# A change to a kernel

A Trainium2 kernel in raw Bass. Each change is traced through the code before it is run; then its result is given, and at the end why.

## The inputs

The reference program's inputs, by name, type and shape:

~~~text
x: float32 [50000, 256]
src: int32 [12500]
dst: int32 [12500]
L0_gnn_W: float32 [256, 8, 32]
L0_gnn_att_src: float32 [8, 32]
L0_gnn_att_dst: float32 [8, 32]
L0_gnn_bias: float32 [256]
L1_gnn_thetas: float32 [3, 256, 256]
L1_gnn_phis: float32 [3, 256, 256]
L1_gnn_gammas: float32 [3, 256]
L1_gnn_betas: float32 [3, 256]
~~~

## The kernel

This version passes the check below. Parts that the changes do not touch are left out, as marked.

~~~python
from contextlib import ExitStack
import struct
import concourse.bass as bass
from concourse import mybir
from concourse.alu_op_type import AluOpType as ALU
ACT = mybir.ActivationFunctionType
AX = mybir.AxisListType
F32 = mybir.dt.float32
I32 = mybir.dt.int32
P = 128
N = 50000
E = 12500
D = 256
H = 8
HD = D // H
L = 3
G = 4
SUP = G * P
NS = -(-E // SUP)
EP = NS * SUP
NC = EP // P
EPS = 1e-5
# ... lines 23 to 37 left out
assert NB * BQ == EP
PR = 10
# ... lines 40 to 45 stand in the diff
assert ROOT * ROOT == D
def gnn(nc, x, src, dst, w, att_src, att_dst, bias, theta_t, phi_t, gammas, betas, out):
    ctx = ExitStack()
    with ctx:
        def sem(name):
            return ctx.enter_context(nc.semaphore(name))
        def sb(name, shape, dt=F32):
            return ctx.enter_context(nc.sbuf_tensor(name, shape, dt))
        same_dram = nc.dram_tensor("same", (EP,), F32).ap()
        next_dram = nc.dram_tensor("next_same", (EP,), F32).ap()
        neg_dram = nc.dram_tensor("not_same", (EP,), F32).ap()
        end_dram = nc.dram_tensor("last_of", (EP,), F32).ap()
# ... lines 58 to 61 left out
        x1_dram = nc.dram_tensor("x1", (N, D), F32).ap()
        x1s_dram = nc.dram_tensor("x1_src", (EP, D), F32).ap()
        agg_dram = [nc.dram_tensor(f"agg{l}", (EP, D), F32).ap() for l in range(L - 1)]
        big = sb("big", [P, NS * 2 * SUP])
        ARENA = 21504
        arena = sb("arena", [P, ARENA])
        def part_of(lo, n, rows=P):
            assert lo + n <= ARENA
            return arena[0:rows, lo:lo + n]
# ... lines 71 to 76 left out
        rbias = sb("rbias", [P, D])
# ... lines 78 to 81 left out
        eps_b = sb("eps_b", [P, 1])
        idx = sb("idx", [P, 6, NC], I32)
        slot_of_pos = sb("slot_of_pos", [P, NC], I32)
        slot = sb("slot", [P, NC], I32)
        D_DST, S_SRC, D_SRC, S_DST, D_END, S_END = range(6)
        ps = ctx.enter_context(nc.psum_tensor("ps", [P, 8, 512], F32))
        bank = [ps[:, i, :] for i in range(8)]
        rbias_ps = bank[7][:, 2 * P:2 * P + D]
# ... lines 90 to 96 left out
        s_params = sem("params")
        s_bias = sem("bias")
# ... lines 99 to 105 left out
        s_masks = sem("masks")
# ... lines 107 to 109 left out
        s_idx = sem("idx")
# ... lines 111 to 114 left out
        s_slot_put = sem("slot_put")
        s_slot_got = sem("slot_got")
# ... lines 117 to 122 stand in the diff
        s_pre_std = sem("pre_std")
        s_pre_newton = sem("pre_newton")
# ... lines 125 to 131 stand in the diff
        s_logits = sem("logits")
        s_score = sem("score")
# ... lines 134 to 156 left out
        s_x1_newton = sem("x1_newton")
        s_x1_shift = sem("x1_shift")
# ... lines 159 to 165 stand in the diff
        s_conv_kept = sem("conv_kept")
        s_near_kept = sem("near_kept")
        s_far_got = [sem(f"far_got_{b}") for b in range(3)]
        s_far_done = sem("far_done")
        s_near_done = sem("near_done")
        s_conv_scan = sem("conv_scan")
        s_conv_summed = sem("conv_summed")
        s_conv_ends = sem("conv_ends")
# ... lines 174 to 192 left out
        s_first = sem("first")
# ... lines 194 to 221 left out
        att = part_of(LISTS + 1161, 512).rearrange("p (a f) -> p a f", a=2)
        watt = part_of(LISTS + 1673, 256)
# ... lines 224 to 229 stand in the diff
        inv = sb("inv", [P, PRE_RING, PR])
        step = sb("step", [P, PR])
        shift = sb("shift", [P, PRE_RING, PR])
        score = sb("score", [H, 2, SUP])
        h_big = big[:, :].rearrange("p (t j q) -> p t j q", t=NS, j=2)
        x1_big = big[:, :].rearrange("p (t g f) -> p t g f", t=NS, g=G)
# ... lines 236 to 253 left out
        RC = 3
        conv_in = part_of(0, 6144).rearrange("p (b a g f) -> p b a g f", b=RC, a=2, g=G)
        far_t = part_of(6144, 2048).rearrange("p (b j q) -> p b j q", b=2, j=2)
        near_t = part_of(8192, 2048).rearrange("p (b j q) -> p b j q", b=2, j=2)
        agg_rows = part_of(10240, 2048).rearrange("p (b g f) -> p b g f", b=2, g=G)
        runmax = part_of(12288, 2048).rearrange("p (b j q) -> p b j q", b=2, j=2)
        sq = part_of(15360, 512)
        thp = part_of(18432, 3072).rearrange("p (l a k f) -> p l a k f", l=L, a=2, k=2)
        mask = part_of(15872, 1024).rearrange("p (b q) -> p b q", b=2)
        mask_n = part_of(16896, 1024).rearrange("p (b q) -> p b q", b=2)
# ... lines 264 to 266 left out
        bn_scale = sb("bn_scale", [P, 2])
        bn_shift = sb("bn_shift", [P, 2])
# ... lines 269 to 278 left out
        msq = sb("msq", [P, DENSE_RING, PR])
        mean_w = sb("mean_w", [P, P])
        node_end = part_of(LISTS + 2000, (PG + 1) * NS, 1).rearrange("p (g t) -> p g t", t=NS)
        tile_first = sb("tile_first", [1, NS])
        tiles_f = sb("tiles_f", [1, PG + 1])
        tiles_needed = sb("tiles_needed", [1, PG + 1], I32)
        def in_steps(stages, count):
            for s in range(count + max(lag for lag, _ in stages)):
# ... lines 287 to 292 stand in the diff
            return slice(g * P * PR, (g + 1) * P * PR), P, PR
        def setup_pool(pl):
# ... lines 295 to 300 left out
            def flip(k, period, lo, hi):
                pl.memset(signs[:, k, :].rearrange("p (a b) -> p a b", b=period)[:, :, lo:hi], -1.0).then_inc(s_signs, 1)
# ... lines 303 to 309 left out
            pl.memset(mean_w[:, :], 1.0 / D).then_inc(s_const, 1)
            pl.iota(node_end.bitcast(I32), pattern=[[P * PR, PG + 1], [0, NS]], base=P * PR, channel_multiplier=0).then_inc(s_const, 1)
# ... lines 312 to 328 left out
        def setup_sync(sp):
            for k, ids in enumerate((dst, src)):
                sp.dma_start(ids_i[0:IDP, k, :], ids[0:E].rearrange("(p q) -> p q", q=IDC)).then_inc(s_ids, 16)
            sp.dma_start(rbias[:, :], bias.partition_broadcast(P)).then_inc(s_bias, 16)
            sp.dma_start(w_sb[:, :, :], w.rearrange("(k p) n -> p k n", p=P)).then_inc(s_params, 16)
            sp.dma_start(att[:, 0, :], att_src.partition_broadcast(P)).then_inc(s_params, 16)
            sp.dma_start(att[:, 1, :], att_dst.partition_broadcast(P)).then_inc(s_params, 16)
            with nc.allow_non_contiguous_dma(reason="small"):
                sp.dma_start(bias_t[:, :], bias.rearrange("(j p) -> p j", p=P)).then_inc(s_params, 16)
                for t, a in enumerate((gammas, betas)):
                    sp.dma_start(gb[:, t, :, :], a).then_inc(s_params, 16)
            sp.wait_ge(s_const, CONST)
            sp.dma_start(slot_dram.rearrange("(p r) c -> p (r c)", p=P), slot_fill).then_inc(s_slot_init, 16)
        PARAMS = 6 * 16
        def keys_dve(v):
# ... lines 344 to 358 left out
            s(v.tensor_scalar(ti, ti, 16, None, ALU.logical_shift_left))
# ... lines 360 to 365 stand in the diff
            n = 0
            turns = 0
# ... lines 368 to 370 left out
            def flip_free(k):
                nonlocal n
                a = sort_buf[cur].rearrange("p (l q) -> p l q", l=2)
                v.tensor_tensor(a, a, signs[:, k, :].unsqueeze(1).to_broadcast([P, 2, P]), ALU.mult).then_inc(s_sort, 1)
# ... lines 375 to 381 left out
            def exchange(source, bit):
# ... lines 383 to 386 left out
                v.tensor_tensor(o[:, :, 1, :], a[:, :, 0, :], a[:, :, 1, :], ALU.max).then_inc(s_sort, 1)
# ... lines 388 to 393 stand in the diff
                c = sort_buf[cur].rearrange("p (x t b) -> p x t b", t=2, b=1 << bit)
# ... lines 395 to 404 left out
            for k in range(1, 7):
# ... lines 406 to 411 stand in the diff
            done()
            flip_partition(0)
            for bit in range(6, -1, -1):
# ... lines 415 to 425 stand in the diff
                for bit in range(5, -1, -1):
# ... lines 427 to 546 left out
        def slot_lookup(pl, c, signal):
            pl.indirect_dma_start(slot[:, c:c + 1], None, slot_dram[:, :],
                                  bass.IndirectOffsetOnAxis(ap=idx[:, S_DST, c:c + 1], axis=0)).then_inc(signal, 16)
        def slots_pool(pl):
            pl.wait_ge(s_idx, 3)
            pl.wait_ge(s_slot_init, 16)
            for c in range(NC):
                pl.indirect_dma_start(slot_dram[:, :], bass.IndirectOffsetOnAxis(ap=idx[:, S_END, c:c + 1], axis=0),
                                      slot_of_pos[:, c:c + 1], None, bounds_check=N - 1, oob_is_err=False).then_inc(s_slot_put, 16)
# ... lines 556 to 586 stand in the diff
                m = v.bn_aggr(mv[0:p, e, n, :], stat[0:p, e, n, :])
            m.then_inc(s_pre_mv, 1)
# ... lines 589 to 597 stand in the diff
            b, e = g % PRE_RING, g % 2
            near, off, d = recip_ps[0:p, 0:r], offset_ps[0:p, 0:r], step[0:p, 0:r]
            v.wait_ge(s_pre_std, g + 1)
# ... lines 601 to 612 stand in the diff
            rows, p, r = node_rows(g)
# ... lines 614 to 620 stand in the diff
            pl.wait_ge(s_idx, 3)
            pl.wait_ge(s_first_turned, 1)
            for t in range(NS):
                par = t % 2
# ... lines 625 to 641 stand in the diff
                        m = pe.transpose(bank[n][:, g * P:(g + 1) * P], rows_in[:, t % 2, a, g, j * P:(j + 1) * P], ident[:, :])
                    m.then_inc(s_row_turned, 1)
            def products(t):
                par = t % 2
                pe.wait_ge(s_row_kept, 4 * t + 4)
                if t:
                    pe.wait_ge(s_score, t)
                else:
                    pe.wait_ge(s_first, 2)
                for n in range(4):
                    a, k = n // 2, n % 2
                    m = pe.matmul(bank[4][0:H, :], v_att[:, a, k, :], turned[:, par, a, k, :], start=(n == 0), stop=(n == 3))
                m.then_inc(s_logits, 1)
                for j in range(2):
                    if t:
                        pe.wait_ge(s_h_kept, 2 * t - 1 + j)
                    for k in range(2):
                        m = pe.matmul(bank[5 + j], w_sb[:, k, j * P:(j + 1) * P], turned[:, par, 0, k, :], start=(k == 0), stop=(k == 1))
                    m.then_inc(s_h_done, 1)
            in_steps([(0, turn), (1, products)], NS)
        def gat_keep(a, t):
# ... lines 663 to 666 left out
            for n in range(4):
# ... lines 668 to 673 stand in the diff
        def gat_score(v, t):
            par = t % 2
            v.wait_ge(s_logits, t + 1)
            if t > 1:
# ... lines 678 to 684 stand in the diff
            sp.dma_start(score_dram[:, t * SUP:(t + 1) * SUP], score[:, t % 2, :]).then_inc(s_score_stored[t % 2], 16)
# ... lines 686 to 711 left out
        def soft_scans(v, step_no, fold, gate_s, gate_n, value, first):
            v.tensor_tensor_scan(fw, gate_s, value, first[0], fold, step_no).then_inc(s_soft, 1)
            v.tensor_tensor_scan(bw[:, ::-1], gate_n[:, ::-1], value[:, ::-1], first[1], fold, step_no).then_inc(s_soft, 1)
        def soft_carry_pe(pe, at, rows_before, cols_before):
            pe.wait_ge(s_soft, at + 2)
            pe.transpose(bank[4][0:1, 0:P], fw[:, BQ - 1:BQ], ident[:, :]).then_inc(s_soft_rows, 1)
            pe.transpose(bank[4][0:1, P:2 * P], bw[:, 0:1], ident[:, :]).then_inc(s_soft_rows, 1)
            pe.wait_ge(s_soft, at + 4)
# ... lines 720 to 753 left out
        def soft_sum_3(v):
# ... lines 755 to 761 left out
            v.reciprocal(bw, fw).then_inc(s_soft, 1)
# ... lines 763 to 768 left out
        def msg_load(sp, t):
# ... lines 770 to 775 left out
            sp.dma_start(al[:, b, :], alpha_dram[:, t * SUP:(t + 1) * SUP]).then_inc(s_al_in[b], 16)
            if t >= MR:
                sp.wait_ge(s_num, 2 * (t - MR) + 2)
            sp.dma_start(same_b[:, b, :], same_dram[t * SUP:(t + 1) * SUP].partition_broadcast(P)).then_inc(s_msg_in[b], 16)
            if t >= MR:
                sp.wait_ge(s_x1_sum, t - MR + 1)
            sp.dma_start(xd[:, b, :, :], xd_dram[t * SUP:(t + 1) * SUP, :].rearrange("(g p) f -> p g f", p=P)).then_inc(s_msg_in[b], 16)
        MSG_IN = 2 * 16
        def msg_dve(v):
            v.wait_ge(s_h_kept, 2 * NS)
            def sums(t):
# ... lines 787 to 792 left out
                    v.wait_ge(s_num_turned, t - 1)
# ... lines 794 to 800 stand in the diff
            def rows(t):
                par = t % 2
                v.wait_ge(s_num_turned, t + 1)
                v.scalar_tensor_tensor(x1_big[:, t, :, :], ps[:, 2 * par:2 * par + 2, :].rearrange("p b (s f) -> p (b s) f", f=D), 0.0,
                                       xd[:, t % MR, :, :], ALU.max, ALU.add).then_inc(s_x1_sum, 1)
                v.wait_ge(s_x1_sum, t + 1)
                for n in range(G):
                    m = v.bn_stats(stat1[:, par, n, :], x1_big[:, t, n, :])
# ... lines 809 to 815 left out
            def finish(t):
                par = t % 2
                near, off, d = recip1_ps, offset1_ps, step1[:, :]
# ... lines 819 to 821 left out
                v.reciprocal(near, std1[:, par, :]).then_inc(s_x1_newton, 1)
                v.wait_ge(s_x1_newton, 4 * t + 1)
                v.scalar_tensor_tensor(d, mv1[:, par, :, 1], EPS, near, ALU.add, ALU.mult).then_inc(s_x1_newton, 1)
                v.scalar_tensor_tensor(off, mv1[:, par, :, 0], -1.0, near, ALU.mult, ALU.mult).then_inc(s_x1_newton, 1)
                v.wait_ge(s_x1_newton, 4 * t + 2)
                v.scalar_tensor_tensor(d, d, -0.5, near, ALU.mult, ALU.mult).then_inc(s_x1_newton, 1)
                v.wait_ge(s_x1_newton, 4 * t + 4)
                v.scalar_tensor_tensor(inv1[:, par, :], d, 1.5, near, ALU.add, ALU.mult).then_inc(s_x1_shift, 1)
# ... lines 830 to 851 left out
        def msg_act(a):
            def stds(t):
# ... lines 854 to 857 left out
                a.activation(std1[:, par, :], mv1[:, par, :, 1], ACT.Sqrt, bias=eps_b[:, :]).then_inc(s_x1_std, 1)
            def normed(t):
                par = t % 2
                a.wait_ge(s_x1_shift, 2 * t + 2)
                for n in range(G):
                    o = x1_big[:, t, n, :]
                    m = a.activation(o, o, ACT.Identity, scale=inv1[:, par, n:n + 1], bias=shift1[:, par, n:n + 1])
# ... lines 865 to 872 stand in the diff
                    pl.indirect_dma_start(x1_dram[:, :], bass.IndirectOffsetOnAxis(ap=idx[:, D_END, t * G + g:t * G + g + 1], axis=0),
                                          x1_big[:, t, g, :], None, bounds_check=N - 1, oob_is_err=False).then_inc(s_x1_put, 16)
                if t < 2 * SLOTS_X1:
                    for c in range(2 * t, 2 * t + 2):
                        slot_lookup(pl, SLOTS_SOFT * G + c, s_slot_got)
# ... lines 878 to 882 left out
        def theta_dve(v):
            v.wait_ge(s_theta, 2 * L * 16)
# ... lines 885 to 887 left out
        far_bank = [bank[2], bank[3]]
        near_bank = [bank[4], bank[5]]
        row_bank = [bank[6], bank[7]]
        def half(j, t):
            return h_big[:, t, j, :]
        def turns_before(l, t):
            return 4 * t if l == 0 else 4 * NS + 2 * NS * (l - 1) + 2 * t
        def tiles_before(par, l, t):
            return l * (NS // 2 + 1 - par) + t // 2
        def ring_before(b, l, t):
            return l * len(range(b, NS, RC)) + t // RC
# ... lines 899 to 914 stand in the diff
                sp.sem_inc(s_agg_ready, 1)
            if l == 0:
                for b in range(RC):
                    sp.wait_ge(s_x1s_stored[b], 16 * len(range(b, NS, RC)))
                sp.sem_inc(s_x1s_ready, 1)
        def first_pool(pl):
            for t in range(NS):
                b = t % RC
# ... lines 923 to 932 stand in the diff
                pl.wait_ge(s_x1s_ready, 1)
                pl.wait_ge(s_slot_got, 16 * G * SLOTS_EARLY)
            for t in range(NS):
                b = t % RC
                if l == 1 and SLOTS_EARLY + t < NS:
                    for c in range(G):
                        slot_lookup(pl, (SLOTS_EARLY + t) * G + c, s_slot_late)
                if l == 1 and t == SLOTS_EARLY:
                    pl.wait_ge(s_slot_late, 16 * G * (NS - SLOTS_EARLY))
                pl.wait_ge(s_conv_turned, turns_before(l, max(t - RC + 1, 0)))
                for g in range(G):
                    pl.indirect_dma_start(conv_in[:, b, 1, g, :], None, agg_dram[l - 1][:, :],
                                          bass.IndirectOffsetOnAxis(ap=slot[:, t * G + g:t * G + g + 1], axis=0)).then_inc(s_far_got[b], 16)
        def conv_pe(pe, l):
            if l == 0:
                pe.wait_ge(s_phi, L)
# ... lines 949 to 967 stand in the diff
                    if tl:
                        pe.wait_ge(s_conv_scan, 2 * tl - 1 + j)
# ... lines 970 to 975 stand in the diff
                    else:
                        pe.wait_ge(s_near_kept, 2 * (tl - NS) + 2)
                    if tl:
                        pe.wait_ge(s_conv_ends, 2 * tl - 1 + j)
# ... lines 980 to 985 stand in the diff
                for b in range(2):
                    if tl:
                        pe.wait_ge(s_agg_kept, 2 * tl - 1 + b)
                    for g in range(2 * b, 2 * b + 2):
# ... lines 990 to 995 stand in the diff
                a.wait_ge(s_bn_ready, l)
            def keep(t):
                tl, par = l * NS + t, t % 2
                if t > 1:
                    a.wait_ge(s_far_done, 2 * tl - 2)
                    a.wait_ge(s_near_done, 2 * tl - 2)
                if l == 0:
                    for n in range(4):
# ... lines 1004 to 1019 stand in the diff
                    a.wait_ge(s_conv_ends, 2 * tl + j + 1)
                    if tl or j:
                        a.wait_ge(s_conv_squared, 2 * tl + j)
                    a.activation(sq, half(j, t), ACT.Square, accum_out=part[:, 1, j, t:t + 1]).then_inc(s_conv_squared, 1)
            def keep_rows(t):
                tl, par = l * NS + t, t % 2
                if tl > 1:
                    a.wait_ge(s_agg_stored[par], 16 * tiles_before(par, l, t))
# ... lines 1028 to 1049 stand in the diff
        def norm_dve(v, l):
            v.wait_ge(s_conv_squared, 2 * NS * (l + 1))
# ... lines 1052 to 1072 left out
        def norm_act(a, l):
            a.wait_ge(s_bn_var, l + 1)
            a.activation(bn[:, 3, :], bn[:, 2, :], ACT.Sqrt, bias=eps_b[:, :]).then_inc(s_bn_std, 1)
        def last_state_dve(v):
            v.tensor_scalar(cvec[:, :], bn_shift[:, :], 0.0, None, ALU.max).then_inc(s_c_steps, 1)
# ... lines 1078 to 1083 left out
            v.tensor_copy(c_rows[:, :], bank[6][:, 0:D]).then_inc(s_c_steps, 1)
# ... lines 1085 to 1087 left out
            v.tensor_scalar(cmean[:, 1:2], cmean[:, 0:1], -1.0 / D, None, ALU.mult).then_inc(s_c_steps, 1)
# ... lines 1089 to 1154 left out
        def dense_sync(sp):
            def load(g):
                rows, p, r = node_rows(g)
# ... lines 1158 to 1162 left out
            def store(g):
                rows, p, r = node_rows(g)
                b = g % DENSE_RING
                sp.wait_ge(s_dense_normed, g + 1)
                sp.dma_start(out[rows, :].rearrange("(p r) f -> p r f", r=r), y_tile[0:p, b, 0:r, :]).then_inc(s_dense_stored[b], 16)
# ... lines 1168 to 1170 left out
        def dense_dve(v):
            def add(g):
                rows, p, r = node_rows(g)
# ... lines 1174 to 1176 left out
                v.tensor_tensor(y, y, c_rows[0:p, :].unsqueeze(1).to_broadcast([p, r, D]), ALU.add).then_inc(s_dense_y, 1)
            def normed(g):
                rows, p, r = node_rows(g)
# ... lines 1180 to 1182 left out
                v.reciprocal(i, std[0:p, g % 2, 0:r]).then_inc(s_dense_newton, 1)
# ... lines 1184 to 1186 left out
                v.scalar_tensor_tensor(d, var, EPS, d, ALU.add, ALU.mult).then_inc(s_dense_newton, 1)
# ... lines 1188 to 1195 left out
        def dense_act(a):
            for g in range(PG + 1):
                rows, p, r = node_rows(g)
# ... lines 1199 to 1204 left out
                for n in range(r):
                    m = a.activation(unused[0:p, n, :], y_tile[0:p, b, n, :], ACT.Square, scale=1.0 / ROOT, accum_out=msq[0:p, b, n:n + 1])
                m.then_inc(s_dense_squares, 1)
                a.wait_ge(s_dense_squares, g + 1)
# ... lines 1209 to 1218 stand in the diff
                if s < NS:
                    xd_store(sp, s)
# ... lines 1221 to 1231 left out
        def _(pool):
# ... lines 1233 to 1237 left out
            for l in range(1, L):
                later_pool(pool, l)
            final_pool(pool)
# ... lines 1241 to 1263 stand in the diff
                pre_std(act, g)
                pre_turnover(g)
            msg_act(act)
            for l in range(L):
# ... lines 1268 to 1270 left out
            dense_act(act)
# ... lines 1272 to 1287 stand in the diff
            def one_group():
                nonlocal g
                pre_finish(dve, g - 1)
                pre_stats(dve, g)
# ... lines 1292 to 1353 left out
~~~

## The check

Each version is built for the chip and then run in the instruction-level simulator with its race detector on. The run must end, and the outputs must be finite and agree with the reference within bounds. A version can fail by a data race, a semaphore race, a deadlock, NaN or inf, wrong values, a read of memory that it has not written, or a refusal by the build. The simulator fills memory that was never written with NaN and refuses most reads of bytes that still belong to an earlier tile. The race detector takes semaphore waits and drains, with what follows from them, as order. Queue order serves between TensorE's matmuls and transposes, except in the row-tile case below; on another engine it does not order a compute instruction's write after an earlier compute instruction's read, whatever the distance. It also counts as data races, when nothing orders them, two engines on one PSUM bank and 32-partition quadrant, reads included; two matmuls from different row tiles of one tiling mode into one bank and quadrant; and two Pool instructions in which different Q7 cores both read or both write the same 16 partitions, the cores being counted from each operand's start partition. A wait on an engine's compute instruction covers its earlier compute instructions. Most reads of SBUF or PSUM bytes last written under another tensor's name are refused, padding included.

## Change 1, to the kernel above

~~~diff
--- before.py
+++ after.py
@@ -40,6 +40,8 @@
 PG = N // (P * PR)
 PTAIL = N - PG * P * PR
 PRE_RING = 4
+PRE_SORT = 4
+PRE_BIG = 8
 assert 0 < PTAIL <= P
 DENSE_RING = 4
 ROOT = 16
@@ -117,6 +119,12 @@
         s_slot_late = sem("slot_late")
         s_rbias = sem("rbias")
         s_pre_x = [sem(f"pre_x_{b}") for b in range(PRE_RING)]
+        s_big_x = [sem(f"big_x_{k}") for k in range(2)]
+        s_big_stored = [sem(f"big_stored_{k}") for k in range(PRE_BIG)]
+        s_row_sum = sem("row_sum")
+        s_row_ready = sem("row_ready")
+        s_row_mean = sem("row_mean")
+        s_row_squares = sem("row_squares")
         s_pre_sum = sem("pre_sum")
         s_pre_stat = sem("pre_stat")
         s_pre_mv = sem("pre_mv")
@@ -125,7 +133,8 @@
         s_pre_shift = sem("pre_shift")
         s_pre_normed = sem("pre_normed")
         s_pre_stored = [sem(f"pre_stored_{b}") for b in range(PRE_RING)]
-        s_row_got = [sem("row_got_0"), sem("row_got_1")]
+        s_src_got = [sem("src_got_0"), sem("src_got_1")]
+        s_dst_got = [sem("dst_got_0"), sem("dst_got_1")]
         s_row_turned = sem("row_turned")
         s_row_kept = sem("row_kept")
         s_xd_stored = [sem("xd_stored_0"), sem("xd_stored_1")]
@@ -159,7 +168,7 @@
         s_x1_normed = sem("x1_normed")
         s_x1_put = sem("x1_put")
         s_conv_mask = [sem("conv_mask_0"), sem("conv_mask_1")]
-        s_conv_got = [sem(f"conv_got_{b}") for b in range(3)]
+        s_near_got = [sem(f"near_got_{b}") for b in range(3)]
         s_x1s_stored = [sem(f"x1s_stored_{b}") for b in range(3)]
         s_x1s_ready = sem("x1s_ready")
         s_conv_turned = sem("conv_turned")
@@ -224,6 +233,10 @@
         rows_in = part_of(0, 4096).rearrange("p (b a g f) -> p b a g f", b=2, a=2, g=G)
         turned = part_of(4096, 4096).rearrange("p (b a j q) -> p b a j q", b=2, a=2, j=2)
         pre = part_of(8192, PRE_RING * PR * D).rearrange("p (b r f) -> p b r f", b=PRE_RING, r=PR)
+        row_unused = part_of(4608, PR * D).rearrange("p (r f) -> p r f", r=PR)
+        row_sum = sb("row_sum", [P, PR])
+        row_mean = sb("row_mean", [P, PRE_SORT, PR])
+        row_var = sb("row_var", [P, PRE_SORT, PR])
         stat = sb("stat", [P, 2, PR, 6])
         mv = sb("mv", [P, 2, PR, 2])
         std = sb("std", [P, 2, PR])
@@ -287,6 +300,28 @@
                 for lag, f in stages:
                     if 0 <= s - lag < count:
                         f(s - lag)
+        def in_big(g):
+            return PRE_SORT <= g < PRE_SORT + PRE_BIG
+        def ring_use(g):
+            return g if g < PRE_SORT else g - PRE_BIG
+        def group_at(use):
+            return use if use < PRE_SORT else use + PRE_BIG
+        RING_USES = PG + 1 - PRE_BIG
+        def pre_rows(g):
+            if in_big(g):
+                lo = NS * 2 * SUP - (PRE_SORT + PRE_BIG - g) * PR * D
+                return big[:, lo:lo + PR * D].rearrange("p (r f) -> p r f", r=PR)
+            return pre[:, ring_use(g) % PRE_RING, :, :]
+        def loaded(e, g):
+            if in_big(g):
+                e.wait_ge(s_big_x[(g - PRE_SORT) * 2 // PRE_BIG], 16)
+            else:
+                e.wait_ge(s_pre_x[ring_use(g) % PRE_RING], 16 * (ring_use(g) // PRE_RING + 1))
+        def all_stored(e):
+            for b in range(PRE_RING):
+                e.wait_ge(s_pre_stored[b], 16 * len(range(b, RING_USES, PRE_RING)))
+            for k in range(PRE_BIG):
+                e.wait_ge(s_big_stored[k], 16)
         def node_rows(g):
             if g == PG:
                 return slice(PG * P * PR, N), PTAIL, 1
@@ -360,6 +395,7 @@
             keys = sort_buf[0].bitcast(I32).rearrange("p (k q) -> p k q", k=2)
             for k in range(2):
                 s(v.tensor_tensor(keys[0:IDP, k, 0:IDC], ti[:, k, :], i[:, 1 - k, :], ALU.bitwise_or))
+        ROW_PIECES = {0: (1, 0, 4), 1: (1, 4, 7), 2: (1, 7, 10), 4: (2, 0, 4), 5: (2, 4, 7), 6: (2, 7, 10), 8: (3, 0, 4), 9: (3, 4, 7), 10: (3, 7, 10)}
         turned_keys = [bank[5][:, 0:2 * P], bank[6][:, 0:2 * P]]
         def sort_dve(v):
             v.wait_ge(s_signs, SIGNS)
@@ -388,6 +424,12 @@
                 n += 2
                 cur = 1 - cur
                 done()
+            def beside_turn():
+                if turns in ROW_PIECES:
+                    rows_add(v, *ROW_PIECES[turns])
+                for g, at in enumerate((3, 7, 12)):
+                    if turns == at:
+                        rows_finish(v, g)
             def exchange_turned(source, bit):
                 nonlocal n, cur
                 a = source.rearrange("p (x t b) -> p x t b", t=2, b=1 << bit)
@@ -406,6 +448,8 @@
                 for bit in range(k - 1, -1, -1):
                     exchange(sort_buf[cur], bit)
                 flip_free(2 + k if k < 6 else 8)
+                if k == 5:
+                    rows_add(v, 0, 0, PR)
             v.wait_ge(s_sign_col, 8)
             v.tensor_copy(sign_col[:, :], bank[7][:, 0:8]).then_inc(s_sort, 1)
             n += 1
@@ -415,11 +459,13 @@
                 exchange(sort_buf[cur], bit)
             for k in range(8, 15):
                 flip_partition(k - 7)
+                beside_turn()
                 turns += 1
                 v.wait_ge(s_sort_turned, 2 * turns)
                 exchange_turned(turned_keys[0], k - 8)
                 for bit in range(k - 9, -1, -1):
                     exchange(sort_buf[cur], bit)
+                beside_turn()
                 turns += 1
                 v.wait_ge(s_sort_turned, 2 * turns)
                 exchange_turned(turned_keys[1], 6)
@@ -556,31 +602,84 @@
             pl.wait_ge(s_slot_put, 16 * NC)
             for c in range(SLOTS_SOFT * G):
                 slot_lookup(pl, c, s_slot_got)
-        def pre_load(a, g):
+        def pre_load(a, use):
+            g = group_at(use)
             rows, p, r = node_rows(g)
-            b, u = g % PRE_RING, g // PRE_RING
+            b, u = use % PRE_RING, use // PRE_RING
             if u:
                 a.wait_ge(s_pre_stored[b], 16 * u)
             a.dma_start(pre[0:p, b, 0:r, :], x[rows, :].rearrange("(p r) f -> p r f", r=r)).then_inc(s_pre_x[b], 16)
+        def big_load_sync(sp):
+            n = PRE_BIG // 2
+            for i in range(2):
+                lo = NS * 2 * SUP - (2 - i) * n * PR * D
+                first = (PRE_SORT + i * n) * P * PR
+                sp.dma_start(big[:, lo:lo + n * PR * D].rearrange("p (k q) -> p k q", k=n),
+                             x[first:first + n * P * PR, :].rearrange("(k p r) f -> p k (r f)", p=P, r=PR)).then_inc(s_big_x[i], 16)
         def pre_store(a, g):
             rows, p, r = node_rows(g)
-            b = g % PRE_RING
+            stored = s_big_stored[g - PRE_SORT] if in_big(g) else s_pre_stored[ring_use(g) % PRE_RING]
             a.wait_ge(s_pre_normed, g + 1)
-            a.dma_start(x1_dram[rows, :].rearrange("(p r) f -> p r f", r=r), pre[0:p, b, 0:r, :]).then_inc(s_pre_stored[b], 16)
+            a.dma_start(x1_dram[rows, :].rearrange("(p r) f -> p r f", r=r), pre_rows(g)[0:p, 0:r, :]).then_inc(stored, 16)
+        def row_bias_dve(v):
+            v.wait_ge(s_bias, 16)
+            v.tensor_scalar(rbias[:, :], rbias[:, :], 0.0, None, ALU.max).then_inc(s_rbias, 1)
+            v.wait_ge(s_rbias, 1)
+        def rows_add(v, g, lo, hi):
+            if lo == 0:
+                loaded(v, g)
+            o = pre_rows(g)[:, lo:hi, :]
+            v.tensor_tensor(o, o, rbias[:, :].unsqueeze(1).to_broadcast([P, hi - lo, D]), ALU.add).then_inc(s_row_sum, hi - lo)
+        def rows_sum_act(a, g):
+            if g > 1:
+                a.wait_ge(s_row_squares, g - 1)
+            for n in range(PR):
+                a.wait_ge(s_row_sum, PR * g + n + 1)
+                a.activation(row_unused[:, n, :], pre_rows(g)[:, n, :], ACT.Copy, accum_out=row_sum[:, n:n + 1]).then_inc(s_row_ready, 1)
+            a.wait_ge(s_row_ready, PR * (g + 1))
+            a.activation(row_mean[:, g, :], row_sum[:, :], ACT.Copy, scale=-1.0 / D).then_inc(s_row_mean, 1)
+        def rows_square_act(a, g):
+            a.wait_ge(s_row_mean, g + 1)
+            for n in range(PR):
+                m = a.activation(row_unused[:, n, :], pre_rows(g)[:, n, :], ACT.Square, bias=row_mean[:, g, n:n + 1],
+                                 accum_out=row_var[:, g, n:n + 1])
+            m.then_inc(s_row_squares, 1)
+            a.wait_ge(s_row_squares, g + 1)
+            if g > 1:
+                a.wait_ge(s_pre_newton, 5 * (g - 1))
+            a.activation(std[:, g % 2, :], row_var[:, g, :], ACT.Sqrt, scale=1.0 / D, bias=eps_b[:, :]).then_inc(s_pre_std, 1)
+        def rows_finish(v, g):
+            d, i = step[:, :], inv[:, g % PRE_RING, :]
+            v.wait_ge(s_pre_std, g + 1)
+            v.reciprocal(i, std[:, g % 2, :]).then_inc(s_pre_newton, 1)
+            v.tensor_scalar(d, row_var[:, g, :], 1.0 / D, EPS, ALU.mult, ALU.add).then_inc(s_pre_newton, 1)
+            v.wait_ge(s_pre_newton, 5 * g + 2)
+            v.tensor_tensor(d, d, i, ALU.mult).then_inc(s_pre_newton, 1)
+            v.wait_ge(s_pre_newton, 5 * g + 3)
+            v.scalar_tensor_tensor(d, d, -0.5, i, ALU.mult, ALU.mult).then_inc(s_pre_newton, 1)
+            v.wait_ge(s_pre_newton, 5 * g + 4)
+            v.scalar_tensor_tensor(i, d, 1.5, i, ALU.add, ALU.mult).then_inc(s_pre_newton, 1)
+            v.wait_ge(s_pre_newton, 5 * g + 5)
+            v.tensor_tensor(shift[:, g % PRE_RING, :], row_mean[:, g, :], i, ALU.mult).then_inc(s_pre_shift, 2)
+        def newtons(g):
+            return 5 * g if g <= PRE_SORT else 5 * PRE_SORT + 4 * (g - PRE_SORT)
         def rbias_dve(v):
             v.wait_ge(s_bias, 16)
-            v.tensor_scalar(rbias_ps, rbias[:, :], 0.0, None, ALU.max).then_inc(s_rbias, 1)
+        def rbias_dve(v):
             v.wait_ge(s_rbias, 1)
+            v.tensor_copy(rbias_ps, rbias[:, :]).then_inc(s_rbias, 1)
+            v.wait_ge(s_rbias, 2)
         def pre_stats(v, g):
             rows, p, r = node_rows(g)
-            b, u, e = g % PRE_RING, g // PRE_RING, g % 2
-            v.wait_ge(s_pre_x[b], 16 * (u + 1))
-            v.tensor_tensor(pre[0:p, b, 0:r, :], pre[0:p, b, 0:r, :], rbias_ps[0:p, :].unsqueeze(1).to_broadcast([p, r, D]), ALU.add).then_inc(s_pre_sum, 1)
-            v.wait_ge(s_pre_sum, g + 1)
+            e, c = g % 2, g - PRE_SORT
+            y = pre_rows(g)[0:p, 0:r, :]
+            loaded(v, g)
+            v.tensor_tensor(y, y, rbias_ps[0:p, :].unsqueeze(1).to_broadcast([p, r, D]), ALU.add).then_inc(s_pre_sum, 1)
+            v.wait_ge(s_pre_sum, c + 1)
             for n in range(r):
-                m = v.bn_stats(stat[0:p, e, n, :], pre[0:p, b, n, :])
+                m = v.bn_stats(stat[0:p, e, n, :], y[:, n, :])
             m.then_inc(s_pre_stat, 1)
-            v.wait_ge(s_pre_stat, g + 1)
+            v.wait_ge(s_pre_stat, c + 1)
             if g > 1:
                 v.wait_ge(s_pre_std, g - 1)
             for n in range(r):
@@ -589,9 +688,8 @@
         def pre_std(a, g):
             rows, p, r = node_rows(g)
             e = g % 2
-            a.wait_ge(s_pre_mv, g + 1)
-            if g > 1:
-                a.wait_ge(s_pre_newton, 4 * (g - 1))
+            a.wait_ge(s_pre_mv, g - PRE_SORT + 1)
+            a.wait_ge(s_pre_newton, newtons(g - 1))
             a.activation(std[0:p, e, 0:r], mv[0:p, e, 0:r, 1], ACT.Sqrt, bias=eps_b[0:p, :]).then_inc(s_pre_std, 1)
         def pre_finish(v, g):
             rows, p, r = node_rows(g)
@@ -601,12 +699,12 @@
             if g >= PRE_RING:
                 v.wait_ge(s_pre_normed, g - PRE_RING + 1)
             v.reciprocal(near, std[0:p, e, 0:r]).then_inc(s_pre_newton, 1)
-            v.wait_ge(s_pre_newton, 4 * g + 1)
+            v.wait_ge(s_pre_newton, newtons(g) + 1)
             v.scalar_tensor_tensor(d, mv[0:p, e, 0:r, 1], EPS, near, ALU.add, ALU.mult).then_inc(s_pre_newton, 1)
             v.scalar_tensor_tensor(off, mv[0:p, e, 0:r, 0], -1.0, near, ALU.mult, ALU.mult).then_inc(s_pre_newton, 1)
-            v.wait_ge(s_pre_newton, 4 * g + 2)
+            v.wait_ge(s_pre_newton, newtons(g) + 2)
             v.scalar_tensor_tensor(d, d, -0.5, near, ALU.mult, ALU.mult).then_inc(s_pre_newton, 1)
-            v.wait_ge(s_pre_newton, 4 * g + 4)
+            v.wait_ge(s_pre_newton, newtons(g) + 4)
             v.scalar_tensor_tensor(inv[0:p, b, 0:r], d, 1.5, near, ALU.add, ALU.mult).then_inc(s_pre_shift, 1)
             v.scalar_tensor_tensor(shift[0:p, b, 0:r], d, 1.5, off, ALU.add, ALU.mult).then_inc(s_pre_shift, 1)
         def pre_norm(a, g):
@@ -614,7 +712,7 @@
             b = g % PRE_RING
             a.wait_ge(s_pre_shift, 2 * g + 2)
             for n in range(r):
-                o = pre[0:p, b, n, :]
+                o = pre_rows(g)[0:p, n, :]
                 m = a.activation(o, o, ACT.Identity, scale=inv[0:p, b, n:n + 1], bias=shift[0:p, b, n:n + 1])
             m.then_inc(s_pre_normed, 1)
         def gat_pool(pl):
@@ -625,17 +723,18 @@
                 if t > 1:
                     pl.wait_ge(s_row_turned, 4 * (t - 1))
                     pl.wait_ge(s_xd_stored[par], 16 * (t // 2))
-                for a, k in ((1, D_DST), (0, D_SRC)):
+                for a, k, got in ((1, D_DST, s_dst_got), (0, D_SRC, s_src_got)):
                     for g in range(G):
                         pl.indirect_dma_start(rows_in[:, par, a, g, :], None, x[:, :],
-                                              bass.IndirectOffsetOnAxis(ap=idx[:, k, t * G + g:t * G + g + 1], axis=0)).then_inc(s_row_got[par], 16)
+                                              bass.IndirectOffsetOnAxis(ap=idx[:, k, t * G + g:t * G + g + 1], axis=0)).then_inc(got[par], 16)
         def gat_pe(pe):
             pe.wait_ge(s_weights, 8)
             pe.wait_ge(s_idx, 3)
             def turn(t):
-                pe.wait_ge(s_row_got[t % 2], 128 * (t // 2 + 1))
                 for n in range(4):
                     a, j = 1 - n // 2, n % 2
+                    if j == 0:
+                        pe.wait_ge((s_src_got, s_dst_got)[a][t % 2], 64 * (t // 2 + 1))
                     if t:
                         pe.wait_ge(s_row_kept, 4 * (t - 1) + n + 1)
                     for g in range(G):
@@ -668,6 +767,10 @@
                 a.wait_ge(s_row_turned, 4 * t + n + 1)
                 a.activation(turned[:, par, 1 - n // 2, n % 2, :], bank[n], ACT.Copy).then_inc(s_row_kept, 1)
         def gat_keep_h(a, t):
+            for k in range(PRE_BIG):
+                lo = NS * 2 * SUP - (PRE_BIG - k) * PR * D
+                if lo < (t + 1) * 2 * SUP and t * 2 * SUP < lo + PR * D:
+                    a.wait_ge(s_big_stored[k], 16)
             for j in range(2):
                 a.wait_ge(s_h_done, 2 * t + j + 1)
                 a.activation(h_big[:, t, j, :], bank[5 + j], ACT.Identity, bias=bias_t[:, j:j + 1]).then_inc(s_h_kept, 1)
@@ -678,7 +781,7 @@
                 v.wait_ge(s_score_stored[par], 16 * (t // 2))
             v.tensor_copy(score[:, par, :], bank[4][0:H, :]).then_inc(s_score, 1)
         def xd_store(sp, t):
-            sp.wait_ge(s_row_got[t % 2], 128 * (t // 2 + 1))
+            sp.wait_ge(s_dst_got[t % 2], 64 * (t // 2 + 1))
             sp.dma_start(xd_dram[t * SUP:(t + 1) * SUP, :].rearrange("(g p) f -> p g f", p=P), rows_in[:, t % 2, 1, :, :]).then_inc(s_xd_stored[t % 2], 16)
         def score_store(sp, t):
             sp.wait_ge(s_score, t + 1)
@@ -794,7 +897,7 @@
                 if t:
                     v.wait_ge(s_num, 2 * t)
                 else:
-                    v.wait_ge(s_pre_stored[0], 16 * len(range(0, PG + 1, PRE_RING)))
+                    v.wait_ge(s_pre_stored[0], 16 * len(range(0, RING_USES, PRE_RING)))
                 for j in range(2):
                     v.tensor_tensor_scan(num[:, par, j, :], same_b[:, b, :], al_ps[:, j, :],
                                          num[:, 1 - par, j, SUP - 1:SUP] if t else 0.0, ALU.mult, ALU.add).then_inc(s_num, 1)
@@ -865,8 +968,7 @@
                 m.then_inc(s_x1_normed, 1)
             in_steps([(0, stds), (1, normed)], NS)
         def x1_pool(pl):
-            for b in range(PRE_RING):
-                pl.wait_ge(s_pre_stored[b], 16 * len(range(b, PG + 1, PRE_RING)))
+            all_stored(pl)
             for t in range(NS):
                 pl.wait_ge(s_x1_normed, t + 1)
                 for g in range(G):
@@ -899,16 +1001,21 @@
         def conv_sync(sp, l):
             def masks(t):
                 if l == 0 and t == 0:
-                    for k in range(PRE_RING):
-                        sp.wait_ge(s_pre_stored[k], 16 * len(range(k, PG + 1, PRE_RING)))
-                if l or t > 1:
-                    sp.wait_ge(s_conv_ends, 2 * (l * NS + max(t - 1, 0)))
-                sp.dma_start(mask[:, t % 2, :], neg_dram[t * SUP:(t + 1) * SUP].partition_broadcast(P)).then_inc(s_conv_mask[t % 2], 16)
-                sp.dma_start(mask_n[:, t % 2, :], end_dram[t * SUP:(t + 1) * SUP].partition_broadcast(P)).then_inc(s_conv_mask[t % 2], 16)
+                    all_stored(sp)
+                tl = l * NS + t
+                if tl > 1:
+                    sp.wait_ge(s_conv_ends, 2 * (tl - 1))
+                for m, flat in ((mask, neg_dram), (mask_n, end_dram)):
+                    sp.dma_start(m[:, tl % 2, :], flat[t % NS * SUP:(t % NS + 1) * SUP].partition_broadcast(P)).then_inc(s_conv_mask[tl % 2], 16)
             def store(t):
                 sp.wait_ge(s_agg_kept, 2 * (l * NS + t) + 2)
                 sp.dma_start(agg_dram[l][t * SUP:(t + 1) * SUP, :].rearrange("(g p) f -> p g f", p=P), agg_rows[:, t % 2, :, :]).then_inc(s_agg_stored[t % 2], 16)
-            in_steps([(0, masks)] + ([(3, store)] if l < L - 1 else []), NS)
+            first = 2 if l else 0
+            for s in range(first, NS + 3):
+                if l < L - 1 and 0 <= s - 3:
+                    store(s - 3)
+                if s < (NS + 2 if l < L - 1 else NS):
+                    masks(s)
             if l < L - 1:
                 for par in range(2):
                     sp.wait_ge(s_agg_stored[par], 16 * tiles_before(par, l + 1, 0))
@@ -923,10 +1030,10 @@
                 if t >= RC:
                     pl.wait_ge(s_x1s_stored[b], 16 * (t // RC))
                     pl.wait_ge(s_conv_turned, turns_before(0, t - RC + 1))
-                for a, k in ((1, S_DST), (0, S_SRC)):
+                for a, k, got in ((1, S_DST, s_far_got), (0, S_SRC, s_near_got)):
                     for g in range(G):
                         pl.indirect_dma_start(conv_in[:, b, a, g, :], None, x1_dram[:, :],
-                                              bass.IndirectOffsetOnAxis(ap=idx[:, k, t * G + g:t * G + g + 1], axis=0)).then_inc(s_conv_got[b], 16)
+                                              bass.IndirectOffsetOnAxis(ap=idx[:, k, t * G + g:t * G + g + 1], axis=0)).then_inc(got[b], 16)
         def later_pool(pl, l):
             pl.wait_ge(s_agg_ready, l)
             if l == 1:
@@ -949,19 +1056,18 @@
                 pe.wait_ge(s_x1_sum, NS)
             def turn(t):
                 b = t % RC
-                if l == 0:
-                    pe.wait_ge(s_conv_got[b], 128 * (t // RC + 1))
-                else:
-                    pe.wait_ge(s_far_got[b], 64 * (ring_before(b, l - 1, t) + 1))
+                pe.wait_ge(s_far_got[b], 64 * (ring_before(b, l, t) + 1))
                 for n in range(4 if l == 0 else 2):
                     a, j = 1 - n // 2, n % 2
+                    if n == 2:
+                        pe.wait_ge(s_near_got[b], 64 * (t // RC + 1))
                     use = turns_before(l, t) + n
                     if use > 1:
                         pe.wait_ge(s_conv_kept, use - 1)
                     for g in range(G):
                         m = pe.transpose(turn_bank[j][:, g * P:(g + 1) * P], conv_in[:, b, a, g, j * P:(j + 1) * P], ident[:, :])
                     m.then_inc(s_conv_turned, 1)
-            def products(t):
+            def far(t):
                 tl, par = l * NS + t, t % 2
                 for j in range(2):
                     pe.wait_ge(s_conv_kept, turns_before(l, t) + 2)
@@ -970,6 +1076,8 @@
                     for k in range(2):
                         m = pe.matmul(far_bank[j], thp[:, l, 0, k, j * P:(j + 1) * P], far_t[:, par, k, :], start=(k == 0), stop=(k == 1))
                     m.then_inc(s_far_done, 1)
+            def near(t):
+                tl, par = l * NS + t, t % 2
                 for j in range(2):
                     if l == 0:
                         pe.wait_ge(s_conv_kept, turns_before(l, t) + 4)
@@ -980,6 +1088,10 @@
                     for k in range(2):
                         m = pe.matmul(near_bank[j], thp[:, l, 1, k, j * P:(j + 1) * P], near_t[:, par, k, :], start=(k == 0), stop=(k == 1))
                     m.then_inc(s_near_done, 1)
+            def products(t):
+                far(t)
+                if l == 0 or t:
+                    near(t)
             def rows(t):
                 tl = l * NS + t
                 pe.wait_ge(s_conv_ends, 2 * tl + 2)
@@ -990,6 +1102,8 @@
                         for k in range(2):
                             m = pe.transpose(row_bank[b][:, (g % 2) * D + k * P:(g % 2) * D + (k + 1) * P], half(k, t)[:, g * P:(g + 1) * P], ident[:, :])
                     m.then_inc(s_agg_turned, 1)
+            if l:
+                near(0)
             in_steps([(0, turn), (1, products)] + ([(2, rows)] if l < L - 1 else []), NS)
         def conv_act(a, l):
             if l:
@@ -1004,16 +1118,16 @@
                         a.wait_ge(s_conv_turned, 4 * t + n + 1)
                         kept = (far_t, near_t)[n // 2]
                         a.activation(kept[:, par, n % 2, :], turn_bank[n % 2], ACT.Copy).then_inc(s_conv_kept, 1)
-                        if n == 0:
+                        if n == 2:
                             b = t % RC
-                            a.wait_ge(s_conv_got[b], 128 * (t // RC + 1))
+                            a.wait_ge(s_near_got[b], 64 * (t // RC + 1))
                             a.dma_start(x1s_dram[t * SUP:(t + 1) * SUP, :].rearrange("(g p) f -> p g f", p=P), conv_in[:, b, 0, :, :]).then_inc(s_x1s_stored[b], 16)
                 else:
                     for j in range(2):
+                        a.activation(near_t[:, par, j, :], half(j, t), ACT.Relu, scale=bn_scale[:, j:j + 1], bias=bn_shift[:, j:j + 1]).then_inc(s_near_kept, 1)
+                    for j in range(2):
                         a.wait_ge(s_conv_turned, turns_before(l, t) + j + 1)
                         a.activation(far_t[:, par, j, :], turn_bank[j], ACT.Relu, scale=bn_scale[:, j:j + 1], bias=bn_shift[:, j:j + 1]).then_inc(s_conv_kept, 1)
-                    for j in range(2):
-                        a.activation(near_t[:, par, j, :], half(j, t), ACT.Relu, scale=bn_scale[:, j:j + 1], bias=bn_shift[:, j:j + 1]).then_inc(s_near_kept, 1)
             def squares(t):
                 tl = l * NS + t
                 for j in range(2):
@@ -1028,22 +1142,22 @@
                 for b in range(2):
                     a.wait_ge(s_agg_turned, 2 * tl + b + 1)
                     a.activation(agg_rows[:, par, 2 * b:2 * b + 2, :].rearrange("p g f -> p (g f)"), row_bank[b], ACT.Copy).then_inc(s_agg_kept, 1)
-            in_steps([(0, keep), (2, squares)] + ([(3, keep_rows)] if l < L - 1 else []), NS)
+            in_steps([(0, keep)] + ([(3, keep_rows)] if l < L - 1 else []) + [(2, squares)], NS)
         def conv_dve(v, l):
             for t in range(NS):
                 tl, par = l * NS + t, t % 2
-                v.wait_ge(s_conv_mask[par], 32 * (tiles_before(par, l, t) + 1))
+                v.wait_ge(s_conv_mask[tl % 2], 32 * (tl // 2 + 1))
                 for j in range(2):
                     v.wait_ge(s_far_done, 2 * tl + j + 1)
                     initial = runmax[:, 1 - par, j, SUP - 1:SUP] if t else 0.0
-                    v.tensor_tensor_scan(runmax[:, par, j, :], mask[:, par, :], far_bank[j], initial, ALU.add, ALU.max).then_inc(s_conv_scan, 1)
+                    v.tensor_tensor_scan(runmax[:, par, j, :], mask[:, tl % 2, :], far_bank[j], initial, ALU.add, ALU.max).then_inc(s_conv_scan, 1)
                 for j in range(2):
                     v.wait_ge(s_conv_scan, 2 * tl + j + 1)
                     v.wait_ge(s_near_done, 2 * tl + j + 1)
                     v.tensor_tensor(near_bank[j], runmax[:, par, j, :], near_bank[j], ALU.add).then_inc(s_conv_summed, 1)
                 for j in range(2):
                     v.wait_ge(s_conv_summed, 2 * tl + j + 1)
-                    v.scalar_tensor_tensor(half(j, t), near_bank[j], 0.0, mask_n[:, par, :], ALU.max, ALU.mult,
+                    v.scalar_tensor_tensor(half(j, t), near_bank[j], 0.0, mask_n[:, tl % 2, :], ALU.max, ALU.mult,
                                            accum_out=part[:, 0, j, t:t + 1]).then_inc(s_conv_ends, 1)
                 v.wait_ge(s_conv_ends, 2 * tl + 2)
         BN_STEPS = 12
@@ -1209,10 +1323,11 @@
                 if g > 1:
                     a.wait_ge(s_dense_newton, 4 * (g - 1))
                 a.activation(std[0:p, g % 2, 0:r], msq[0:p, b, 0:r], ACT.Sqrt, bias=eps_b[0:p, :]).then_inc(s_dense_std, 1)
-        EARLY = NS
+        EARLY = PRE_SORT + NS
         @block.sync
         def _(sp):
             setup_sync(sp)
+            big_load_sync(sp)
             lists_sync(sp)
             soft_masks_sync(sp)
             for s in range(NS + 1):
@@ -1241,23 +1356,30 @@
         @block.scalar
         def _(act):
             act.wait_ge(s_ids, 32)
-            for g in range(PRE_RING):
-                pre_load(act, g)
+            for use in range(PRE_SORT):
+                pre_load(act, use)
             act.wait_ge(s_const, CONST)
-            act.wait_ge(s_params, PARAMS)
             def pre_turnover(g):
                 pre_norm(act, g)
                 pre_store(act, g)
-                if 1 <= g and g - 1 + PRE_RING <= PG:
-                    pre_load(act, g - 1 + PRE_RING)
+                if not in_big(g) and ring_use(g) and ring_use(g) - 1 + PRE_RING < RING_USES:
+                    pre_load(act, ring_use(g) - 1 + PRE_RING)
+            rows_sum_act(act, 0)
+            rows_square_act(act, 0)
+            for g in range(1, PRE_SORT):
+                rows_sum_act(act, g)
+                pre_turnover(g - 1)
+                rows_square_act(act, g)
+            pre_turnover(PRE_SORT - 1)
+            act.wait_ge(s_params, PARAMS)
             for s in range(NS + 2):
                 if s < NS:
                     gat_keep(act, s)
                 if 1 <= s <= NS:
                     gat_keep_h(act, s - 1)
-                    pre_std(act, s - 1)
+                    pre_std(act, PRE_SORT + s - 1)
                 if 2 <= s:
-                    pre_turnover(s - 2)
+                    pre_turnover(PRE_SORT + s - 2)
             for g in range(EARLY, PG + 1):
                 if g == EARLY + 2:
                     soft_exp_act(act)
@@ -1272,16 +1394,18 @@
         @block.vector
         def _(dve):
             keys_dve(dve)
+            row_bias_dve(dve)
             sort_dve(dve)
             lists_dve(dve)
+            rows_finish(dve, PRE_SORT - 1)
             rbias_dve(dve)
             weights_dve(dve)
             first_dve(dve)
             for t in range(NS):
                 gat_score(dve, t)
                 if t:
-                    pre_finish(dve, t - 1)
-                pre_stats(dve, t)
+                    pre_finish(dve, PRE_SORT + t - 1)
+                pre_stats(dve, PRE_SORT + t)
             g = EARLY
             soft_flags_dve(dve)
             soft_rows_dve(dve)
~~~

### Trace

**Step 1. Hunks in order.**
- Constants: PRE_SORT=4, PRE_BIG=8.
- Semaphores: `s_big_x`, `s_big_stored`, `s_row_*`. `s_row_got` becomes `s_src_got`/`s_dst_got`, and `s_conv_got` becomes `s_near_got` plus `s_far_got`.
- Buffers: `row_unused` (arena 4608–7168), `row_sum`, `row_mean`, `row_var`.
- Helpers: `ring_use`, `pre_rows`, `loaded`, `all_stored`.
- Sort: `beside_turn`, `ROW_PIECES`, and one `rows_add` at k=5.
- Node groups: 0–3 run during the sort, 4–11 live in `big`, 12–39 in the ring; `newtons`; rbias clamped in SBUF, then copied to bank 7.
- GAT: split gather waits, and `gat_keep_h` waits on `s_big_stored`.
- Conv: masks prefetched across layers, `far`/`near` split with `near(0)` hoisted, `keep` and `squares` reordered.
- Drivers: EARLY=29, new prologues.

**Step 2. Do the `big` addresses agree?** `big` has 25·1024=25600 columns. `pre_rows(4)` starts at 25600−8·2560=5120, and `pre_rows(11)` at 23040. `big_load_sync` i=0 starts at 25600−2·4·2560=5120 and reads from row 4·1280. `loaded` picks index (g−4)·2//8: groups 4–7 use 0, groups 8–11 use 1, each with one DMA of 16. They agree. Whether an unseen early buffer uses columns 5120 and up is not printed.

**Step 3. Does `h_big` overwrite a group too early?** Tile t covers 1024t to 1024(t+1). Tiles 0–4 end at 5120. Tile 5 meets group 4 and waits `s_big_stored[0]`. That store is issued at s=2, while `gat_keep_h(5)` runs at s=6. Tile 7 meets k=0 and k=1, stored by s=3. Tile 22 meets k=6 (20480–23040) and k=7; group 11 is stored at s=9 and the write comes at s=23. There is no race and no cycle.

**Step 4. The ring.** RING_USES=40−8=32. `pre_turnover(1)` loads use 4 (group 12, slot 0) after `s_pre_stored[0]`≥16, from group 0's earlier store. Groups 4–11 load nothing. Group 12 (use 4) loads use 7 into slot 3 after group 3's store. Use 31 is group 39, with p=80 and r=1. Each slot gets 8 stores, matching `len(range(b, 32, 4))`.

**Step 5. Sort-time arithmetic and counts.** Group 0 adds 10 to `s_row_sum`; groups 1–3 add 4, 3, 3 at turns 0–2, 4–6, 8–10. `rows_sum_act` for g=1, n=3 wants 14, which the first piece gives; n=4 wants 15, met only by 17. Each piece covers the row read.
The mean is −sum/D; the square uses it as bias; std is Sqrt(var/D+eps). `rows_finish` raises newton five times, and every dependent read has a wait (5g+2 to 5g+5). The shift is −mean·inv, and `s_pre_shift` rises by 2. The values are right.

**Step 6. Same-engine hazards there.** Could `row_unused` be rewritten unordered on ScalarE? Squares follow `s_row_mean`, which follows `s_row_ready` ≥10(g+1); the next sums follow `a.wait_ge(s_row_squares, g + 1)`. `row_sum` is rewritten only after the mean was waited for. `step` is rewritten in the next `rows_finish` after the 5g+5 wait. `std` slot g%2 waits 5(g−1), past `rows_finish(g-2)`. The in-place `pre_norm` waits on the shift, itself after the squares. The PSUM skill page names VectorE and ScalarE as PSUM writers of 4-byte types, so the fp32 `tensor_copy` to `rbias_ps` is legal. The first `rbias_dve` is replaced by the second, whose waits of 1 and 2 match `row_bias_dve`'s increment and its own.

**Step 7. Can the sort deadlock on ScalarE?** `rows_finish(0)` at turn 3 needs `s_pre_std` 1, which needs only group 0's add at k=5. Finish 1 at turn 7 needs the adds through turn 2 and finish 0. Finish 2 at turn 12 needs turn 6 and finish 1. Finish 3 follows `lists_dve`, with adds done by turn 10. ScalarE first waits for ids and constants only, and `s_params` comes later. No cycle appears in the printed lines.

**Step 8. Hand-over to the old path.** `newtons(4)`=20, so `pre_finish(4)` waits 21, 22, 24. `pre_std(4)` waits `newtons(3)`=15, after `std` slot 0 was read by finish 2. `pre_std(6)` waits 24, the end of `pre_finish(4)`. `s_pre_sum` and its kin count from c=g−4, while `s_pre_std` counts from 0 including the sort groups: `pre_stats(4)` waits 3. The loop ends with `pre_stats(28)`, and `one_group` goes on at 29. How many calls follow is left out.

**Step 9. GAT gathers.** n=0,1 use a=1 and wait dst 64(t//2+1); n=2 waits src. Pool's refill waits `s_row_turned` and `s_xd_stored`, so both PE and SP have passed their waits before the next increments. That bars a semaphore race.

**Step 10. Conv gathers.** `s_far_got` now counts layer 0 too, and `ring_before(b, l, t)` includes it: layer 1, b=0, t=0 wants 64·(9+1). `later_pool` t=0 waits all 100 earlier turns. `s_near_got` has two waiters, PE and ScalarE; a refill waits for both the turn and `s_x1s_stored`, which follows ScalarE's wait.

**Step 11. Mask prefetch.** Layer 0, s=25 loads tl=25 into slot 1 after `s_conv_ends` ≥48, so tile 23 is finished; s=26 loads tl=26 after 50. Layer 1 starts at s=2 (tl=27, waits 52). Stores run s=3..27. Layer 2 loads s=2..24. DVE's wait at tl=25 is 32·13 on slot 1: tiles 1,3,…,25 are 13. Slot and count match. `store(s-3)` ahead of `masks(s)` needs `keep_rows(s-3)`, which needs `keep(s)` and PE turn s; neither needs mask s.

**Step 12. Hoisted `near(0)`.** At l=1 it waits near_kept 2, which ScalarE now raises before any `s_conv_turned` wait; with the old order this would cycle, as turn(0) follows `near(0)`. It also waits `s_conv_ends` 49+j, so banks 4 and 5 are free of DVE. `s_bn_ready` follows all squares, so `near_t` slots are free. `products(0)` then skips it, so `s_near_done` stays one pair per tile. DVE rewrites `half(j,t)` only after near_done, hence after the relu read.

**Step 13. Step order in `conv_act`.** `keep_rows(s-3)` before `squares(s-2)` needs PE rows(s−3) and the store of tile s−5, both already reachable.

**Step 14. Space.** The new tensors take 40+160+160=360 bytes per partition, which is small. Whether arena 4608–7168 is free during the sort rests on left-out offsets; the later `turned` writes there follow on ScalarE after waited squares.

**Step 15. Weighing.** No fault was found in the printed lines. The riskiest new access is the parking of groups 4–11 in `big` beneath `h_big`, closed by `a.wait_ge(s_big_stored[k], 16)`. The remaining doubt is in the unseen arena layout and `one_group` calls. The forecast is that it should pass.

Verdict before the run: it passes the check (chance of passing: 82 in 100).

### Result

The version passed the check. It also gave the right result on a Trainium2 chip.

## Why change 1 passed

A near version failed with a semaphore race:

~~~text
SemaphoreRace: Activation (I-5024) waits for semaphore $132 big_stored_1 >= 16, which can be met by Activation (I-4889) (incremented it to 16) and also by Activation (I-5011) (incremented it to 32): on hardware the wait may pass after either.
~~~

From that version to this one:

~~~diff
--- before.py
+++ after.py
@@ -121,5 +121,5 @@
         s_pre_x = [sem(f"pre_x_{b}") for b in range(PRE_RING)]
         s_big_x = [sem(f"big_x_{k}") for k in range(2)]
-        s_big_stored = [sem(f"big_stored_{k}") for k in range(4)]
+        s_big_stored = [sem(f"big_stored_{k}") for k in range(PRE_BIG)]
         s_row_sum = sem("row_sum")
         s_row_ready = sem("row_ready")
@@ -321,6 +321,6 @@
             for b in range(PRE_RING):
                 e.wait_ge(s_pre_stored[b], 16 * len(range(b, RING_USES, PRE_RING)))
-            for k in range(4):
-                e.wait_ge(s_big_stored[k], 16 * (PRE_BIG // 4))
+            for k in range(PRE_BIG):
+                e.wait_ge(s_big_stored[k], 16)
         def node_rows(g):
             if g == PG:
@@ -619,5 +619,5 @@
         def pre_store(a, g):
             rows, p, r = node_rows(g)
-            stored = s_big_stored[(g - PRE_SORT) % 4] if in_big(g) else s_pre_stored[ring_use(g) % PRE_RING]
+            stored = s_big_stored[g - PRE_SORT] if in_big(g) else s_pre_stored[ring_use(g) % PRE_RING]
             a.wait_ge(s_pre_normed, g + 1)
             a.dma_start(x1_dram[rows, :].rearrange("(p r) f -> p r f", r=r), pre_rows(g)[0:p, 0:r, :]).then_inc(stored, 16)
@@ -771,5 +771,5 @@
                 lo = NS * 2 * SUP - (PRE_BIG - k) * PR * D
                 if lo < (t + 1) * 2 * SUP and t * 2 * SUP < lo + PR * D:
-                    a.wait_ge(s_big_stored[k % 4], 16 * (k // 4 + 1))
+                    a.wait_ge(s_big_stored[k], 16)
             for j in range(2):
                 a.wait_ge(s_h_done, 2 * t + j + 1)
~~~

The easiest place to break is parking groups 4–11 in `big` under `h_big`. `gat_keep_h` may overwrite a group only after its store has read it. The line that ensures this is `a.wait_ge(s_big_stored[k], 16)`, with one semaphore per group.

The near version had four semaphores, indexed `(g - PRE_SORT) % 4`, so groups 5 and 9 (k=1 and k=5) both incremented `big_stored_1`. By the loops, k=1 is stored at s=3 and k=5 at s=7. The first wait on k=1 is tile 7's (columns 7168–8192), at s=8. Both increments are issued by then, so 16 can come from either store. I-4889, I-5011 and I-5024 are likely these two stores and that wait. Slot 0 escapes: tile 5 waits at s=6 before group 8's store is issued in the same pass.

The rule comes from the message: a wait that different increments can meet is a race, unless each increment it did not count is ordered after the wait or after the increments it counted. The Trainium skill's DMA page gives the hardware reason: a DMA's semaphore parts arrive engine by engine, so DMAs in flight need one semaphore each when a wait counts only some of them. Tile 7 could then overwrite group 5 while its store still reads. Harm from the near version on a chip: not run.

The trace in hindsight. The forecast was right. Step 3 decided it: its columns (5120, 20480–23040) and its passes (s=2, 3, 6, 9, 23) recount correctly, and step 15 names the line that holds. Neither step says why each group needs its own semaphore, the point the near version failed on. Steps 2, 8 and 14 left doubts on unprinted lines: early use of `big`, the number of `one_group` calls, and the arena during the sort. Step 7 also covered printed lines only. The pass settles these for the simulator, and the chip's right result agrees on the run made.

To carry over. When DMA stores of several buffers share a semaphore, check whether a later store can be issued before the wait for an earlier one, with nothing ordering it after the earlier one's completion: if so, a threshold that does not count the later one does not say which store finished.
